# A change to a kernel

A Trainium2 kernel in raw Bass. Each change is traced through the code before it is run; then its result is given, and at the end why.

## The inputs

The reference program's inputs, by name, type and shape:

~~~text
L0_attn_a_hidden_states: float32 [16, 512, 128]
L0_attn_a_c_attn_w: float32 [128, 384]
L0_attn_a_c_attn_b: float32 [384]
L0_attn_a_c_proj_w: float32 [128, 128]
L0_attn_a_c_proj_b: float32 [128]
L0_attn_b_Wq: float32 [128, 128]
L0_attn_b_bq: float32 [128]
L0_attn_b_Wk: float32 [128, 128]
L0_attn_b_bk: float32 [128]
L0_attn_b_Wv: float32 [128, 128]
L0_attn_b_bv: float32 [128]
L0_attn_b_Wo: float32 [128, 128]
L0_attn_b_bo: float32 [128]
L0_ffn_w1_w: float32 [512, 128]
L0_ffn_w1_s: float32 [512]
L0_ffn_w2_w: float32 [512, 128]
L0_ffn_w2_s: float32 [512]
L0_ffn_h1_w: float32 [512, 512]
L0_ffn_h1_s: float32 [512]
L0_ffn_h2_w: float32 [512, 512]
L0_ffn_h2_s: float32 [512]
L0_ffn_w3_w: float32 [128, 512]
L0_ffn_w3_s: float32 [128]
~~~

## The kernel

This version passes the check below. Parts that the changes do not touch are left out, as marked.

~~~python
from contextlib import ExitStack
import concourse.bass as bass
# ... lines 3 to 8 stand in the diff
AX = mybir.AxisListType
P = 128
B = 16
S = 512
D = 128
H = 16
HD = D // H
T = S // P
F = 512
FT = F // P
EPS = 1e-5
FOCUS = 1.6
FOCUS_HEADS = 3
SCALE = float(HD) ** -0.5
PAIRS = H // 2
HALF = PAIRS // 2
GROUPS = H // 4
TERMS = 6
KROWS = TERMS * HD
AUG = 2
# ... lines 29 to 34 stand in the diff
    if isinstance(value, int) and value <= 0:
        return
    eng.wait_ge(sem, value)
def wait_apart(eng, s, sem, value):
    if isinstance(value, int):
        wait(eng, sem, value)
        return
    eng.wait_ge(sem, value)
    eng.sem_inc(s["waited"], 1)
def program(nc, a, out):
    ctx = ExitStack()
    with ctx:
        def sb(name, shape, dt=F32):
            return ctx.enter_context(nc.sbuf_tensor(name, shape, dt))
        def sem(name):
            return ctx.enter_context(nc.semaphore(name))
# ... lines 51 to 53 left out
        m["x"] = sb("x", [P, B, T, D])
        m["ident"] = sb("ident", [P, P])
        m["ident_b"] = sb("ident_b", [P, P], BF16)
        m["mask_q"] = sb("mask_q", [P, P], BF16)
        m["mask_k"] = sb("mask_k", [P, P], BF16)
        m["half"] = sb("half", [P, T])
        m["stats"] = sb("stats", [P, T, 6])
        m["mv"] = sb("mv", [P, T, 2])
# ... lines 62 to 110 stand in the diff
        m["d_den"] = dram("d_den", (4, GROUPS, S), F32)
        m["d_rden"] = dram("d_rden", (4, GROUPS, S), F32)
        setup(nc, ctx, sem, m, a)
        for stage in (lambda sem: attention(nc, sem, m, a, "a", causal=True),
                      lambda sem: ffn(nc, sem, m, a, "fa", None),
                      lambda sem: attention(nc, sem, m, a, "b", causal=False),
                      lambda sem: ffn(nc, sem, m, a, "fb", out)):
            own = []
            stage(lambda name: own.append(nc.alloc_semaphore(name=name)) or own[-1])
            nc.all_engine_barrier()
            nc.clear_and_free_semaphores(own)
            nc.all_engine_barrier()
def setup(nc, ctx, sem, m, a):
# ... lines 124 to 130 stand in the diff
            pool.memset(m["ident"][:], 0.0)
            pool.memset(m["ident_b"][:], 0.0)
            pool.memset(m["mask_q"][:], 0.0)
            pool.memset(m["mask_k"][:], 0.0).then_inc(ready, 1)
            pool.wait_ge(ready, 1)
            for name in ("ident", "ident_b"):
                pool.affine_select(out=m[name][:], in_=m[name][:], compare_op=ALU.not_equal, fill=1.0,
                                   base=0, pattern=[[-1, P]], channel_multiplier=1)
            pool.affine_select(out=m["mask_q"][:], in_=m["mask_q"][:], compare_op=ALU.is_ge, fill=MASKED,
                               base=0, pattern=[[1, P]], channel_multiplier=-1)
            pool.affine_select(out=m["mask_k"][:], in_=m["mask_k"][:], compare_op=ALU.is_ge, fill=MASKED,
                               base=0, pattern=[[-1, P]], channel_multiplier=1).then_inc(ready, 1)
            pool.wait_ge(ready, 2)
# ... lines 144 to 158 stand in the diff
                sp.dma_start(m["x"][:, lo:hi], a["x"][lo:hi].rearrange("b (t p) d -> p b t d", p=P))\
                    .then_inc(loaded, 16)
            sp.wait_ge(loaded, 64)
def norm_stats(dve, m, s, b, first=None):
    wait(dve, s["xhat"], b)
    if first is not None:
        first()
    for t in range(T):
        last = dve.bn_stats(m["stats"][:, t], m["x"][:, b, t, :])
    last.then_inc(s["stats"], 1)
    wait_apart(dve, s, s["stats"], b + 1)
    for t in range(T):
        last = dve.bn_aggr(m["mv"][:, t], m["stats"][:, t])
    last.then_inc(s["mv"], 1)
def norm_rstd(pool, m, s, b):
    wait_apart(pool, s, s["mv"], b + 1)
    pool.tensor_scalar(m["var"][:], m["mv"][:, :, 1], EPS, None, ALU.add).then_inc(s["var"], 1)
    pool.wait_ge(s["var"], b + 1)
    wait(pool, s["xhat"], b)
    pool.tensor_tensor(m["rstd"][:], m["var"][:], m["half"][:], ALU.pow).then_inc(s["rstd"], 1)
def norm_apply(dve, m, s, b):
    dve.wait_ge(s["rstd"], b + 1)
    wait(dve, s["xT_ps"], b)
    for t in range(T):
        last = dve.tensor_scalar(m["xhat"][:, t, :], m["x"][:, b, t, :], m["mv"][:, t, 0:1],
                                 m["rstd"][:, t:t + 1], ALU.subtract, ALU.mult)
    last.then_inc(s["xhat"], 1)
# ... lines 186 to 198 stand in the diff
    def pipeline(eng, step):
        for n in range(4):
            step(n, n % 2)
        with eng.Fori(2, B // 2) as i:
            step(2 * i, 0)
            step(2 * i + 1, 1)
        for n in range(B, B + 3):
            step(n, n % 2)
    def on(n, lag):
        return not isinstance(n, int) or 0 <= n - lag < B
# ... lines 209 to 212 left out
    def misc_free(pe, n, name):
        index, back = user[name], 0
        while True:
            index -= 1
            if index < 0:
                index, back = index + len(misc), back + 1
                if isinstance(n, int) and n - back < 0:
                    return
            before, lag = misc[index]
# ... lines 222 to 228 stand in the diff
            sp.dma_start(m["bias_col"][:], w["bias_col"]).then_inc(s["loads"], 16)
            for i, name in enumerate(("bias_v", "bias_o")):
                sp.dma_start(m["bias_row"][:, i, :], w[name].partition_broadcast(P)).then_inc(s["loads"], 16)
            if rotary:
                sp.dma_start(m["rope"][:], w["rope"].rearrange("n p t -> p n t")).then_inc(s["loads"], 16)
            else:
                sp.dma_start(m["focus"][:], a["focus"]).then_inc(s["focus"], 16)
            def aug(n, h, b, c):
                wait_apart(sp, s, s[f"nm_row{h}"], b + 1)
                sp.dma_start(m["d_nm"][h].rearrange("o c p t -> (o c p) t"), m["nm_rows"][:, h, :])\
                    .then_inc(s["nm_out"], 16)
                wait_apart(sp, s, s["nm_out"], count(32, b, 16 * (h + 1)))
                for o in range(2):
# ... lines 242 to 247 stand in the diff
                    b = n - 3
                    wait_apart(sp, s, s["o_raw"], count(GROUPS, b, GROUPS))
                    for g in range(4):
                        sp.dma_start(m["d_num"][:, g], m["o_raw"][32 * g:32 * g + HD]).then_inc(s["o_out"], 16)
                        sp.dma_start(m["d_den"][g:g + 1], m["o_raw"][32 * g + HD:32 * g + HD + 1])\
# ... lines 253 to 266 left out
                if on(n, 0):
                    b = n
                    for i, name in enumerate(("stored_q", "stored_k")):
# ... lines 270 to 272 left out
                        for o in range(2):
                            parts = m["parts"][64 * o:64 * (o + 1), i]
# ... lines 275 to 285 left out
                for h in range(2):
                    if on(n, 0):
                        b = n
                        wait_apart(sp, s, s["score"], count(4 * UNITS, b - 2, 2 * UNITS * (h + 1)))
                        for i, stack in enumerate((m["stack_q"][c], m["stack_k"][c])):
                            for o in range(2):
                                src = m["d_stack"][i, o].rearrange("t d p n -> (t d) p n")
                                sp.dma_start(stack[64 * o:64 * o + KROWS, HALF * h:HALF * (h + 1), :],
# ... lines 294 to 299 stand in the diff
            for c in range(2):
                last = pool.memset(m["v_aug"][c][:], 1.0)
            last.then_inc(s["ones"], 1)
            pool.wait_ge(s["loads"], 80 if rotary else 64)
            def step(n, c):
                if on(n, 2):
                    negated_max_parts(n - 2, 1)
                if on(n, 0):
# ... lines 308 to 312 left out
                    for i, name in enumerate(("q", "k")):
                        pool.wait_ge(s[name], b + 1)
                        wait_apart(pool, s, s["stored_q" if i == 0 else "stored_k"], count(96, b))
                        full, part = m["qf"][:, i], m["parts"][:, i]
                        pool.tensor_copy(part[:, 0], full).then_inc(s["qh"], 1)
                        pool.wait_ge(s["qh"], count(2, b, i + 1))
                        pool.tensor_tensor(m["rest"][:], full, part[:, 0], ALU.subtract).then_inc(s["qr"], 1)
                        wait_apart(pool, s, s["qr"], count(2, b, i + 1))
                        pool.tensor_copy(part[:, 1], m["rest"][:]).then_inc(s["qm"], 1)
                        pool.wait_ge(s["qm"], count(2, b, i + 1))
                        pool.tensor_tensor(part[:, 2], m["rest"][:], part[:, 1], ALU.subtract).then_inc(s["parts"], 1)
# ... lines 324 to 330 left out
                    pool.tensor_tensor(m["oT"][:], m["o_num"][:], m["o_rden"][:], ALU.mult).then_inc(s["oT"], 1)
                if on(n, 0):
# ... lines 333 to 335 left out
                    to, v = m["v_aug"][c], m["v"][:].rearrange("p t (h d) -> p t h d", h=H)
# ... lines 337 to 339 left out
                    pool.tensor_copy(to[:, :, lo:H, 0:HD], v[:, :, lo:H]).then_inc(s["v_aug"], 1)
            def negated_max_parts(b, h):
                pool.wait_ge(s["max"], count(MAXES, b, MAXES // 2 * (h + 1)))
                wait_apart(pool, s, s[f"nm_ps{h}"], b)
                full = m["negmax"][:, :, :, HALF * h:HALF * (h + 1)]
                parts = m["nm_parts"][:, :, h]
# ... lines 346 to 348 left out
            if causal:
                pool.wait_ge(s["focus"], 16)
                pool.wait_ge(s["ones"], 1)
                for c in range(2):
                    last = pool.tensor_copy(m["v_aug"][c][:, :, 0:FOCUS_HEADS, :],
                                            m["focus"][:].rearrange("p t (h o) -> p t h o", o=1)
                                            .broadcast_to([P, T, FOCUS_HEADS, 32]))
                last.then_inc(s["ones"], 1)
                pool.wait_ge(s["ones"], 2)
# ... lines 358 to 364 stand in the diff
                    wait(dve, s["parts"], count(2, b, i - 1))
                    dve.tensor_scalar(m["qf"][:, i], m["ps_misc"][:], m["bias_col"][:, i:i + 1],
                                      1.0 if i else SCALE, ALU.add, ALU.mult).then_inc(s[name], 1)
                    return
                dve.wait_ge(s[f"{name}_ps"], b + 1)
                wait(dve, s["parts"], count(2, b, i - 1))
                dve.scalar_tensor_tensor(out=m["qf"][:, i], in0=m["ps_misc"][:], scalar=m["bias_col"][:, i:i + 1],
# ... lines 372 to 375 left out
                dve.scalar_tensor_tensor(out=m["turned"][:], in0=m["ps_misc"][:],
                                         scalar=m["bias_col"][:, 2 + i:3 + i], in1=m["rope"][:, 2 * i + 1],
                                         op0=ALU.add, op1=ALU.mult).then_inc(s[f"{name}_turn"], 1)
                dve.wait_ge(s[f"{name}_turn"], b + 1)
                dve.wait_ge(s[f"{name}_main"], b + 1)
                dve.tensor_tensor(m["qf"][:, i], m["qf"][:, i], m["turned"][:], ALU.add).then_inc(s[name], 1)
# ... lines 382 to 387 left out
                dve.tensor_reduce(m["negmax"][:, t, :, p], m["ps_max"][:, 2 * (k % 2):2 * (k % 2) + 2, 0:keys],
                                  AX.X, ALU.max, negate=True).then_inc(s["max"], 1)
            def step(n, c):
                for u in range(UNITS):
# ... lines 392 to 410 left out
                    if on(n, 3):
                        b = n - 3
                        if u == 5:
                            dve.wait_ge(s["den"], count(16, b, 16))
                            wait(dve, s["rden_out"], count(16, b))
                            dve.reciprocal(m["rden"][:], m["den"][:]).then_inc(s["rden"], 1)
                        if u == SLOT["proj"] + 1:
                            dve.wait_ge(s["proj"], b + 1)
                            dve.wait_ge(s["biased"], b + 1)
                            dve.tensor_tensor(m["x"][:, b], m["ps_misc"][:].rearrange("p (t d) -> p t d", t=T),
                                              m["x"][:, b], ALU.add).then_inc(s["resid"], 1)
# ... lines 422 to 427 stand in the diff
            def nm_row(b, h):
                act.wait_ge(s[f"nm_ps{h}"], b + 1)
                wait(act, s["nm_out"], count(32, b - 1, 16 * (h + 1)))
                act.activation(m["nm_rows"][:, h, :], m["ps_misc"][0:16, 0:S // 2].bitcast(BF16), ACT.Copy)\
                    .then_inc(s[f"nm_row{h}"], 1)
            def group_out(b, G):
                act.wait_ge(s["pv"], count(UNITS, b, T * (G + 1)))
                wait(act, s["o_out"], count(128, b))
                act.activation(m["o_raw"][:, G], m["ps_out"][:], ACT.Copy).then_inc(s["o_raw"], 1)
            def step(n, c):
                for u in range(UNITS):
                    if u == SLOT["nm1"] + 1 and on(n, 2):
                        nm_row(n - 2, 1)
                    if u == SLOT["nm0"] + 1 and on(n, 1):
                        nm_row(n - 1, 0)
                    if u == SLOT["xT"] + 1 and on(n, 0):
                        act.wait_ge(s["xT_ps"], n + 1)
                        wait(act, s["v_ps"], n)
                        act.activation(m["xT"][:], m["ps_misc"][:], ACT.Copy).then_inc(s["xT"], 1)
                    for g in range(4):
                        if g == 2 and u == 1 and on(n, 3):
                            group_out(n - 3, GROUPS - 1)
                        if not on(n, 2):
                            continue
                        b = n - 2
                        if g == 2 and u % T == 1 and u > T:
                            group_out(b, u // T - 1)
                        if g == 0:
                            wait(act, s["pv"], count(UNITS, b, u - 1))
                        act.wait_ge(s["score"], count(4 * UNITS, b, 4 * u + g + 1))
# ... lines 458 to 463 stand in the diff
            pe.wait_ge(s["loads"], 80 if rotary else 64)
            def score(b, c, u, g):
                G, j = u // T, u % T
                p, o = 2 * G + g // 2, g % 2
                if g == 0 and u % (UNITS // 2) == 0:
                    h = u // (UNITS // 2)
                    pe.wait_ge(s[f"half{h}"], count(64, b, 64))
                    pe.wait_ge(s[f"aug{h}"], count(32, b, 32))
                wait(pe, s["prob"], count(4 * UNITS, b, 4 * u + g - 1))
                lo, rows = width(j), slice(64 * o, 64 * o + KROWS + AUG)
                last = pe.matmul(m["ps_score"][:, g % 2, 0:S - lo], m["stack_k"][c][rows, p, P * j:P * (j + 1)],
                                 m["stack_q"][c][rows, p, lo:S], start=True, stop=True)
                if causal:
                    last = pe.matmul(m["ps_score"][:, g % 2, 0:P], m["mask_k"][:], m["ident_b"][:],
                                     start=False, stop=True, skip_group_check=True)
                last.then_inc(s["score"], 1)
            def maxes(b, c, k):
                p, t = k // T, k % T
                if k % (MAXES // 2) == 0:
                    pe.wait_ge(s[f"half{k // (MAXES // 2)}"], count(64, b, 64))
                wait(pe, s["max"], count(MAXES, b, k - 1))
                keys = P * (t + 1) if causal else S
                for o in range(2):
                    rows = slice(64 * o, 64 * o + KROWS)
                    to = m["ps_max"][:, 2 * (k % 2) + o]
                    last = pe.matmul(to[:, 0:keys], m["stack_q"][c][rows, p, P * t:P * (t + 1)],
                                     m["stack_k"][c][rows, p, 0:keys], start=True, stop=True)
                if causal:
                    for o in range(2):
                        last = pe.matmul(m["ps_max"][:, 2 * (k % 2) + o, keys - P:keys], m["mask_q"][:],
                                         m["ident_b"][:], start=False, stop=True, skip_group_check=True)
                last.then_inc(s["max_ps"], 1)
# ... lines 496 to 520 left out
            def misc_work(n, u):
# ... lines 522 to 525 left out
                if u == SLOT["proj"] and on(n, 3):
                    pe.wait_ge(s["oT"], n - 3 + 1)
                    misc_free(pe, n, "resid")
                    for t in range(T):
                        last = pe.matmul(m["ps_misc"][:, P * t:P * (t + 1)], m["oT"][:, P * t:P * (t + 1)],
# ... lines 531 to 534 left out
                if u == SLOT["xT"]:
                    pe.wait_ge(s["xhat"], n + 1)
                    misc_free(pe, n, "xT")
                    for t in range(T):
                        last = pe.transpose(m["ps_misc"][:, P * t:P * (t + 1)], m["xhat"][:, t, :], m["ident"][:])
# ... lines 540 to 548 left out
                if u == SLOT["v"]:
                    misc_free(pe, n, "v")
                    for t in range(T):
                        last = pe.matmul(m["ps_misc"][:, P * t:P * (t + 1)], m["xT"][:, P * t:P * (t + 1)],
                                         m["weights"][:, W_V], start=True, stop=True)
                    last.then_inc(s["v_ps"], 1)
            def step(n, c):
                for u in range(UNITS):
# ... lines 557 to 710 stand in the diff
    return np.array([(4 * G + g) * HD + d for d in range(HD) for g in range(4) for G in range(GROUPS)])
def rope_tables():
    inv = np.float32(1.0) / np.float32(10000.0) ** (np.arange(0, HD, 2, dtype=np.float32) / np.float32(HD))
    theta = np.arange(S, dtype=np.float32)[:, None] * inv[None, :].astype(np.float32)
# ... lines 715 to 717 left out
    scale = np.float32(SCALE)
# ... lines 719 to 762 left out
~~~

## The check

Each version is built for the chip and then run in the instruction-level simulator with its race detector on. The run must end, and the outputs must be finite and agree with the reference within bounds. A version can fail by a data race, a semaphore race, a deadlock, NaN or inf, wrong values, a read of memory that it has not written, or a refusal by the build. The simulator fills memory that was never written with NaN and refuses most reads of bytes that still belong to an earlier tile.

## Change 1, to the kernel above

~~~diff
--- before.py
+++ after.py
@@ -3,6 +3,8 @@
 import numpy as np
 from concourse import mybir
 F32 = mybir.dt.float32
+F32R = mybir.dt.float32r
+I32 = mybir.dt.int32
 BF16 = mybir.dt.bfloat16
 ALU = mybir.AluOpType
 ACT = mybir.ActivationFunctionType
@@ -29,6 +31,9 @@
 UNITS = GROUPS * T
 MAXES = PAIRS * T
 MASKED = -1.0e30
+W_AT = {"a": 0, "b": F, "h1": 2 * F, "h2": 2 * F + FT * F, "out": 2 * F + 2 * FT * F}
+W_COLS = W_AT["out"] + FT * D
+W_PIECES = [("prob0", "h1", FT * F), ("prob1", "h2", FT * F), ("o_raw", "a", F), ("o_raw", "b", F), ("o_raw", "out", FT * D)]
 def count(per, b, more=0):
     return per * b + more
 def wait(eng, sem, value):
@@ -62,49 +67,17 @@
         m["var"] = sb("var", [P, T])
         m["rstd"] = sb("rstd", [P, T])
         m["xhat"] = sb("xhat", [P, T, D])
-        m["xT"] = sb("xT", [P, S])
-        m["weights"] = sb("weights", [P, 16, P])
-        m["bias_col"] = sb("bias_col", [P, 4])
-        m["bias_row"] = sb("bias_row", [P, 2, D])
-        m["rope"] = sb("rope", [P, 4, S])
-        m["stack_q"] = [sb(f"stack_q{c}", [P, PAIRS, S], BF16) for c in range(2)]
-        m["stack_k"] = [sb(f"stack_k{c}", [P, PAIRS, S], BF16) for c in range(2)]
-        m["v_aug"] = [sb(f"v_aug{c}", [P, T, H, 32]) for c in range(2)]
-        m["v"] = sb("v", [P, T, D])
-        m["qf"] = sb("qf", [P, 2, S])
-        m["turned"] = sb("turned", [P, S])
-        m["rest"] = sb("rest", [P, S])
-        m["parts"] = sb("parts", [P, 2, 3, S], BF16)
-        m["prob"] = [sb(f"prob{c}", [P, 4, S]) for c in range(2)]
-        m["negmax"] = sb("negmax", [P, T, 2, PAIRS])
-        m["nm_parts"] = sb("nm_parts", [P, T, 2, 2, 2, HALF], BF16)
-        m["nm_rows"] = sb("nm_rows", [2 * 2 * HALF, 2, S], BF16)
-        m["o_raw"] = sb("o_raw", [P, GROUPS, S])
-        m["den"] = sb("den", [P, H * S // P])
-        m["rden"] = sb("rden", [P, H * S // P])
-        m["o_num"] = sb("o_num", [P, S])
-        m["o_rden"] = sb("o_rden", [P, S])
-        m["oT"] = sb("oT", [P, S])
         ps = [ctx.enter_context(nc.psum_tensor(f"ps{i}", [P, 512], F32)) for i in range(2)]
         m["ps_misc"], m["ps_out"] = ps
         m["ps_score"] = ctx.enter_context(nc.psum_tensor("ps_score", [P, 2, 512], F32))
         m["ps_max"] = ctx.enter_context(nc.psum_tensor("ps_max", [P, 4, 512], F32))
         m["ps_hid"], m["ps_a"], m["ps_b"] = m["ps_score"], m["ps_max"][:, 0:2], m["ps_max"][:, 2:4]
         m["focus"] = sb("focus", [P, T, FOCUS_HEADS])
-        m["w_a"] = sb("w_a", [P, F])
-        m["w_b"] = sb("w_b", [P, F])
-        m["w_h1"] = sb("w_h1", [P, FT, F])
-        m["w_h2"] = sb("w_h2", [P, FT, F])
-        m["w_out"] = sb("w_out", [P, FT, D])
+        m["w_hi"] = sb("w_hi", [P, W_COLS], F32R)
+        m["w_lo"] = sb("w_lo", [P, W_COLS], F32R)
+        m["w_rest"] = sb("w_rest", [P, len(W_PIECES)])
         m["s_col"] = sb("s_col", [P, 4, FT])
-        m["s_half"] = sb("s_half", [P, FT])
-        m["s_gate"] = sb("s_gate", [P, FT])
         m["s3_row"] = sb("s3_row", [P, D])
-        m["tanh"] = sb("tanh", [P, 2, S])
-        m["ut"] = sb("ut", [P, 2, S])
-        m["h1"] = sb("h1", [P, FT, S])
-        m["h2"], m["h3"] = m["prob"]
-        m["y"] = sb("y", [P, T, D])
         m["d_stack"] = dram("d_stack", (2, 2, TERMS, HD, PAIRS, S), BF16)
         m["d_nm"] = dram("d_nm", (2, 2, 2, HALF, S), BF16)
         m["d_num"] = dram("d_num", (HD, 4, GROUPS, S), F32)
@@ -124,7 +97,7 @@
     ready = sem("setup_ready")
     loaded = sem("setup_loaded")
     m["waited"] = sem("waited")
-    m["ffn_loaded"], m["ffn_loads"] = sem("ffn_loaded"), 7 * 16
+    m["ffn_loaded"], m["ffn_loads"] = sem("ffn_loaded"), 2 * 16
     with nc.Block() as block:
         @block.gpsimd
         def _(pool):
@@ -144,15 +117,8 @@
         @block.vector
         def _(dve):
             dve.memset(m["half"][:], -0.5)
-            for c in range(2):
-                for o in range(2):
-                    dve.memset(m["stack_k"][c][64 * o + 32:64 * o + 64, :, :], 1.0)
         @block.sync
         def _(sp):
-            for name in ("w_a", "w_b"):
-                sp.dma_start(m[name][:], a[name]).then_inc(m["ffn_loaded"], 16)
-            for name in ("w_h1", "w_h2", "w_out"):
-                sp.dma_start(m[name][:], a[name].rearrange("(k p) f -> p k f", p=P)).then_inc(m["ffn_loaded"], 16)
             sp.dma_start(m["s_col"][:], a["s_col"]).then_inc(m["ffn_loaded"], 16)
             sp.dma_start(m["s3_row"][:], a["s3"].partition_broadcast(P)).then_inc(m["ffn_loaded"], 16)
             for lo, hi in ((0, 4), (4, 8), (8, 12), (12, 16)):
@@ -186,13 +152,39 @@
 def attention(nc, sem, m, a, tag, causal):
     w = a[tag]
     rotary = not causal
-    names = ("loads", "focus", "ones", "stats", "mv", "var", "rstd", "xhat", "biased", "xT_ps", "xT", "q_ps", "q_main", "qr_ps",
+    names = ("loads", "w_raw", "w_hi", "w_lo", "w_rest", "k_ones", "focus", "ones", "stats", "mv", "var", "rstd", "xhat", "biased", "xT_ps", "xT", "q_ps", "q_main", "qr_ps",
              "q_turn", "q", "k_ps", "k_main", "kr_ps", "k_turn", "k", "v_ps", "v", "v_aug", "qh", "qr", "qm", "parts", "stored_q", "stored_k",
              "half0", "half1", "max_ps", "max", "nmh", "nm", "nm_ps0", "nm_ps1", "nm_row0", "nm_row1",
              "nm_out", "aug0", "aug1", "score", "prob", "pv", "o_raw", "o_out", "den", "rden", "rden_out",
              "o_in", "r_in", "oT", "proj", "resid")
     s = {n: sem(f"{tag}_{n}") for n in names}
     s["waited"] = m["waited"]
+    own = ExitStack()
+    def sb(name, shape, dt=F32):
+        return own.enter_context(nc.sbuf_tensor(f"{tag}_{name}", shape, dt))
+    m["xT"] = sb("xT", [P, S])
+    m["weights"] = sb("weights", [P, 16, P])
+    m["bias_col"] = sb("bias_col", [P, 4])
+    m["bias_row"] = sb("bias_row", [P, 2, D])
+    m["rope"] = sb("rope", [P, 4, S])
+    m["stack_q"] = [sb(f"stack_q{c}", [P, PAIRS, S], BF16) for c in range(2)]
+    m["stack_k"] = [sb(f"stack_k{c}", [P, PAIRS, S], BF16) for c in range(2)]
+    m["v_aug"] = [sb(f"v_aug{c}", [P, T, H, 32]) for c in range(2)]
+    m["v"] = sb("v", [P, T, D])
+    m["qf"] = sb("qf", [P, 2, S])
+    m["turned"] = sb("turned", [P, S])
+    m["rest"] = sb("rest", [P, S])
+    m["parts"] = sb("parts", [P, 2, 3, S], BF16)
+    m["prob"] = [sb(f"prob{c}", [P, 4, S]) for c in range(2)]
+    m["negmax"] = sb("negmax", [P, T, 2, PAIRS])
+    m["nm_parts"] = sb("nm_parts", [P, T, 2, 2, 2, HALF], BF16)
+    m["nm_rows"] = sb("nm_rows", [2 * 2 * HALF, 2, S], BF16)
+    m["o_raw"] = sb("o_raw", [P, GROUPS, S])
+    m["den"] = sb("den", [P, H * S // P])
+    m["rden"] = sb("rden", [P, H * S // P])
+    m["o_num"] = sb("o_num", [P, S])
+    m["o_rden"] = sb("o_rden", [P, S])
+    m["oT"] = sb("oT", [P, S])
     W_Q, W_K, W_V, W_QR, W_KR, W_O = range(6)
     def width(j):
         return P * j if causal else 0
@@ -222,7 +214,14 @@
             if on(n - back if isinstance(n, int) else n, lag):
                 pe.wait_ge(s[before], n - back - lag + 1)
                 return
-    with nc.Block() as block:
+    def raw(i):
+        place, name, cols = W_PIECES[i]
+        k = cols // (D if name == "out" else F)
+        if place == "o_raw":
+            at = cols * (i - 2)
+            return m["o_raw"][:].rearrange("p g t -> p (g t)")[:, at:at + cols].rearrange("p (k f) -> p k f", k=k)
+        return m["prob"][i][:]
+    with own, nc.Block() as block:
         @block.sync
         def _(sp):
             sp.dma_start(m["weights"][:, 0:6, :], w["w"].rearrange("n k m -> k n m")).then_inc(s["loads"], 16)
@@ -242,6 +241,8 @@
                     sp.dma_start(m["stack_q"][c][64 * o + KROWS:64 * o + KROWS + AUG, HALF * h:HALF * (h + 1), :],
                                  m["d_nm"][h, o]).then_inc(s[f"aug{h}"], 16)
             def step(n, c):
+                if isinstance(n, int) and n == 0:
+                    sp.wait_ge(s["k_ones"], 1)
                 if on(n, 2):
                     aug(n, 1, n - 2, c)
                 if on(n, 3):
@@ -294,6 +295,10 @@
                                              src[:, HALF * h:HALF * (h + 1), :]).then_inc(s[f"half{h}"], 16)
                     if h == 0 and on(n, 1):
                         aug(n, 0, n - 1, 1 - c)
+            if causal:
+                for i, (place, name, cols) in enumerate(W_PIECES):
+                    sp.dma_start(raw(i), a["w_" + name].rearrange("(k p) f -> p k f", p=P))\
+                        .then_inc(s["w_raw"], 16)
             pipeline(sp, step)
         @block.gpsimd
         def _(pool):
@@ -358,7 +363,23 @@
             pipeline(pool, step)
         @block.vector
         def _(dve):
+            for c in range(2):
+                for o in range(2):
+                    last = dve.memset(m["stack_k"][c][64 * o + 32:64 * o + 64, :, :], 1.0)
+            last.then_inc(s["k_ones"], 1)
             dve.wait_ge(s["loads"], 80 if rotary else 64)
+            def split_weights():
+                dve.wait_ge(s["w_raw"], 16 * len(W_PIECES))
+                for i, (_, name, cols) in enumerate(W_PIECES):
+                    at = slice(W_AT[name], W_AT[name] + cols)
+                    full = raw(i).rearrange("p k f -> p (k f)")
+                    dve.tensor_copy(m["w_hi"][:, at], full).then_inc(s["w_hi"], 1)
+                    dve.wait_ge(s["w_hi"], i + 1)
+                    dve.tensor_tensor(m["w_lo"][:, at], full, m["w_hi"][:, at].bitcast(F32), ALU.subtract)\
+                        .then_inc(s["w_lo"], 1)
+                    dve.wait_ge(s["w_lo"], i + 1)
+                    dve.tensor_reduce(m["w_rest"][:, i:i + 1], m["w_lo"][:, at].bitcast(F32), AX.X, ALU.max,
+                                      apply_absolute_value=True).then_inc(s["w_rest"], 1)
             def project(b, name, i):
                 if not rotary:
                     dve.wait_ge(s[f"{name}_ps"], b + 1)
@@ -422,6 +443,8 @@
                     if on(n, 1):
                         max_of(n - 1, 2 * u)
                         max_of(n - 1, 2 * u + 1)
+                if causal and isinstance(n, int) and n == 0:
+                    split_weights()
             pipeline(dve, step)
         @block.scalar
         def _(act):
@@ -458,6 +481,8 @@
                         lo = width(u % T)
                         act.activation(m["prob"][u % 2][:, g, lo:S], m["ps_score"][:, g % 2, 0:S - lo], ACT.Exp)\
                             .then_inc(s["prob"], 1)
+            if causal:
+                act.wait_ge(s["w_rest"], len(W_PIECES))
             pipeline(act, step)
         @block.tensor
         def _(pe):
@@ -557,154 +582,232 @@
                     if on(n, 2):
                         score(n - 2, c, u, 0)
                         score(n - 2, c, u, 1)
-                    if on(n, 1):
-                        maxes(n - 1, 1 - c, 2 * u)
-                    if on(n, 2):
-                        score(n - 2, c, u, 2)
-                    if on(n, 1):
-                        maxes(n - 1, 1 - c, 2 * u + 1)
-                    if on(n, 2):
-                        score(n - 2, c, u, 3)
                     if u == 0 and on(n, 3):
                         weigh(n - 3, 1 - c, UNITS - 1)
                     if u > 0 and on(n, 2):
                         weigh(n - 2, c, u - 1)
+                    if on(n, 2):
+                        score(n - 2, c, u, 2)
+                        score(n - 2, c, u, 3)
+                    if on(n, 1):
+                        maxes(n - 1, 1 - c, 2 * u)
+                        maxes(n - 1, 1 - c, 2 * u + 1)
                     misc_work(n, u)
             pipeline(pe, step)
 SLOT = {"nm1": 1, "xT": 2, "q": 3, "qr": 4, "k": 5, "kr": 6, "v": 7, "nm0": 9, "proj": 13}
 def ffn(nc, sem, m, a, tag, out):
-    names = ("halved", "stats", "mv", "var", "rstd", "xhat", "xT_ps", "xT", "a_ps", "b_ps", "tanh", "ut", "h1",
-             "l2_ps", "h2", "l3_ps", "h3", "y_ps", "y", "resid", "stored")
+    names = ("halved", "flag", "stats", "mv", "var", "rstd", "xhat", "xT_ps", "xT_hi", "xT", "a_ps", "b_ps",
+             "tanh", "ut", "h1f", "h1_hi", "h1", "l2_ps", "h2f", "h2_hi", "h2", "l3_ps", "h3f", "h3_hi", "h3",
+             "y_ps", "y", "resid", "stored")
     s = {n: sem(f"{tag}_{n}") for n in names}
     s["waited"] = m["waited"]
-    def pipeline(eng, step):
-        step(0)
-        step(1)
-        with eng.Fori(2, B) as n:
-            step(n)
-        step(B)
-    def first(n):
-        return not isinstance(n, int) or n < B
-    def second(n):
-        return not isinstance(n, int) or n > 0
-    with nc.Block() as block:
-        @block.sync
-        def _(sp):
-            def step(n):
-                if second(n):
-                    wait_apart(sp, s, s["resid"], n)
-                    sp.dma_start(out[n - 1].rearrange("(t p) d -> p t d", p=P), m["x"][:, n - 1])\
-                        .then_inc(s["stored"], 16)
-            if out is not None:
-                pipeline(sp, step)
-                sp.wait_ge(s["stored"], 16 * B)
-        @block.gpsimd
-        def _(pool):
-            pipeline(pool, lambda n: norm_rstd(pool, m, s, n) if first(n) else None)
-        @block.vector
-        def _(dve):
-            dve.wait_ge(m["ffn_loaded"], m["ffn_loads"])
-            dve.tensor_scalar(m["s_half"][:], m["s_col"][:, 0], 0.5, None, ALU.mult).then_inc(s["halved"], 1)
-            dve.wait_ge(s["halved"], 1)
-            dve.tensor_tensor(m["s_gate"][:], m["s_half"][:], m["s_col"][:, 1], ALU.mult).then_inc(s["halved"], 1)
-            dve.wait_ge(s["halved"], 2)
-            def step(n):
-                if first(n):
-                    norm_stats(dve, m, s, n)
-                    norm_apply(dve, m, s, n)
+    with ExitStack() as own:
+        def sb(name, shape, dt=F32):
+            return own.enter_context(nc.sbuf_tensor(f"{tag}_{name}", shape, dt))
+        xT = sb("xT", [P, 2, S], F32R)
+        tanh, ut, h1f = (sb(name, [P, 2, S]) for name in ("tanh", "ut", "h1f"))
+        hf = {2: sb("h2f", [P, 2, S]), 3: sb("h3f", [P, 2, S])}
+        h = {k: sb(f"h{k}", [P, 2, FT, S], F32R) for k in (1, 2, 3)}
+        y = sb("y", [P, T, D])
+        s_half, s_gate = sb("s_half", [P, FT]), sb("s_gate", [P, FT])
+        flags, flag_f, flag = sb("flags", [P, 1]), sb("flag_f", [1, 1]), sb("flag", [1, 1], I32)
+        w_hi, w_lo = m["w_hi"], m["w_lo"]
+        def pipeline(eng, step):
+            for n in range(3):
+                step(n)
+            with eng.Fori(3, B - 1) as n:
+                step(n)
+            for n in range(B - 1, B + 2):
+                step(n)
+        def on(n, lag):
+            return not isinstance(n, int) or 0 <= n - lag < B
+        with nc.Block() as block:
+            @block.sync
+            def _(sp):
+                def step(n):
+                    if on(n, 2):
+                        wait_apart(sp, s, s["resid"], n - 1)
+                        sp.dma_start(out[n - 2].rearrange("(t p) d -> p t d", p=P), m["x"][:, n - 2])\
+                            .then_inc(s["stored"], 16)
+                if out is not None:
+                    pipeline(sp, step)
+                    sp.wait_ge(s["stored"], 16 * B)
+            @block.gpsimd
+            def _(pool):
+                def low(b, k):
                     for f in range(FT):
-                        dve.wait_ge(s["tanh"], count(FT, n, f + 1))
-                        dve.scalar_tensor_tensor(out=m["ut"][:, f % 2], in0=m["tanh"][:, f % 2], scalar=1.0,
-                                                 in1=m["ps_a"][:, f % 2], op0=ALU.add, op1=ALU.mult)\
-                            .then_inc(s["ut"], 1)
-                        dve.wait_ge(s["ut"], count(FT, n, f + 1))
-                        dve.wait_ge(s["b_ps"], count(FT, n, f + 1))
+                        pool.wait_ge(s[f"h{k}_hi"], count(FT, b, f + 1))
+                        pool.tensor_tensor(h[k][:, 1, f], hf[k][:, f % 2], h[k][:, 0, f], ALU.subtract)\
+                            .then_inc(s[f"h{k}"], 1)
+                def step(n):
+                    if on(n, 1):
+                        low(n - 1, 2)
+                    if on(n, -1):
+                        norm_rstd(pool, m, s, n + 1)
+                    if on(n, 1):
+                        low(n - 1, 3)
+                norm_rstd(pool, m, s, 0)
+                pipeline(pool, step)
+            @block.vector
+            def _(dve):
+                dve.wait_ge(m["ffn_loaded"], m["ffn_loads"])
+                dve.tensor_scalar(s_half[:], m["s_col"][:, 0], 0.5, None, ALU.mult).then_inc(s["halved"], 1)
+                dve.wait_ge(s["halved"], 1)
+                dve.tensor_tensor(s_gate[:], s_half[:], m["s_col"][:, 1], ALU.mult)
+                dve.tensor_reduce(flags[:], m["w_rest"][:], AX.X, ALU.max).then_inc(s["halved"], 1)
+                dve.wait_ge(s["flag"], 1)
+                dve.tensor_reduce(flag_f[:], m["ps_misc"][0:1, 0:P], AX.X, ALU.max).then_inc(s["halved"], 1)
+                dve.wait_ge(s["halved"], 3)
+                dve.tensor_scalar(flag[:], flag_f[:], 0.0, None, ALU.is_gt).then_inc(s["halved"], 1)
+                norm_stats(dve, m, s, 0)
+                norm_apply(dve, m, s, 0)
+                def gated(n, f):
+                    dve.wait_ge(s["tanh"], count(FT, n, f + 1))
+                    dve.scalar_tensor_tensor(out=ut[:, f % 2], in0=tanh[:, f % 2], scalar=1.0,
+                                             in1=m["ps_a"][:, f % 2], op0=ALU.add, op1=ALU.mult)\
+                        .then_inc(s["ut"], 1)
+                    dve.wait_ge(s["ut"], count(FT, n, f + 1))
+                    dve.wait_ge(s["b_ps"], count(FT, n, f + 1))
+                    dve.scalar_tensor_tensor(out=h1f[:, f % 2], in0=m["ps_b"][:, f % 2],
+                                             scalar=s_gate[:, f:f + 1], in1=ut[:, f % 2],
+                                             op0=ALU.mult, op1=ALU.mult).then_inc(s["h1f"], 1)
+                    dve.wait_ge(s["h1f"], count(FT, n, f + 1))
+                    if f == 0:
+                        wait(dve, s["l2_ps"], count(FT, n))
+                    dve.tensor_copy(h[1][:, 0, f], h1f[:, f % 2]).then_inc(s["h1_hi"], 1)
+                    dve.wait_ge(s["h1_hi"], count(FT, n, f + 1))
+                    dve.tensor_tensor(h[1][:, 1, f], h1f[:, f % 2], h[1][:, 0, f], ALU.subtract)\
+                        .then_inc(s["h1"], 1)
+                def step(n):
+                    if on(n, 0):
+                        dve.wait_ge(s["xT_hi"], n + 1)
+                        dve.tensor_tensor(xT[:, 1], m["ps_misc"][:], xT[:, 0], ALU.subtract).then_inc(s["xT"], 1)
+                    if on(n, 2):
+                        b = n - 2
+                        wait(dve, s["resid"], b)
+                        dve.wait_ge(s["y_ps"], b + 1)
+                        dve.tensor_tensor(y[:], m["ps_out"][:].rearrange("p (t d) -> p t d", t=T),
+                                          m["s3_row"][:].rearrange("p (o d) -> p o d", o=1)
+                                          .broadcast_to([P, T, D]), ALU.mult).then_inc(s["y"], 1)
+                        dve.wait_ge(s["y"], b + 1)
+                        dve.tensor_tensor(m["x"][:, b], y[:], m["x"][:, b], ALU.add).then_inc(s["resid"], 1)
+                    if on(n, -1):
+                        norm_stats(dve, m, s, n + 1)
+                    if on(n, 0):
+                        gated(n, 0)
+                        gated(n, 1)
+                    if on(n, -1):
+                        norm_apply(dve, m, s, n + 1)
+                    if on(n, 0):
+                        gated(n, 2)
+                        gated(n, 3)
+                pipeline(dve, step)
+            @block.scalar
+            def _(act):
+                act.wait_ge(s["halved"], 2)
+                def gelu(b, k, reader):
+                    for f in range(FT):
+                        act.wait_ge(s[f"l{k}_ps"], count(FT, b, f + 1))
+                        wait(act, s[f"h{k}"], count(FT, b, f - 1))
+                        act.activation(hf[k][:, f % 2], m["ps_hid"][:, f % 2], ACT.Gelu,
+                                       scale=m["s_col"][:, k, f:f + 1]).then_inc(s[f"h{k}f"], 1)
+                        act.wait_ge(s[f"h{k}f"], count(FT, b, f + 1))
                         if f == 0:
-                            wait(dve, s["l2_ps"], count(FT, n))
-                        dve.scalar_tensor_tensor(out=m["h1"][:, f], in0=m["ps_b"][:, f % 2],
-                                                 scalar=m["s_gate"][:, f:f + 1], in1=m["ut"][:, f % 2],
-                                                 op0=ALU.mult, op1=ALU.mult).then_inc(s["h1"], 1)
-                if second(n):
-                    b = n - 1
-                    wait(dve, s["resid"], b)
-                    dve.wait_ge(s["y_ps"], b + 1)
-                    dve.tensor_tensor(m["y"][:], m["ps_out"][:].rearrange("p (t d) -> p t d", t=T),
-                                      m["s3_row"][:].rearrange("p (o d) -> p o d", o=1).broadcast_to([P, T, D]),
-                                      ALU.mult).then_inc(s["y"], 1)
-                    dve.wait_ge(s["y"], b + 1)
-                    dve.tensor_tensor(m["x"][:, b], m["y"][:], m["x"][:, b], ALU.add).then_inc(s["resid"], 1)
-            pipeline(dve, step)
-        @block.scalar
-        def _(act):
-            act.wait_ge(s["halved"], 2)
-            def gelu(b, ps, col, to, done, src, reader):
-                for f in range(FT):
-                    act.wait_ge(s[src], count(FT, b, f + 1))
-                    if f == 0:
-                        wait(act, s[reader], b if reader == "y_ps" else count(FT, b))
-                    act.activation(m[to][:, f], m[ps][:, f % 2], ACT.Gelu, scale=m["s_col"][:, col, f:f + 1])\
-                        .then_inc(s[done], 1)
-            def step(n):
-                if second(n):
-                    gelu(n - 1, "ps_hid", 2, "h2", "h2", "l2_ps", "l3_ps")
-                if first(n):
-                    act.wait_ge(s["xT_ps"], n + 1)
-                    wait(act, s["b_ps"], count(FT, n))
-                    act.activation(m["xT"][:], m["ps_misc"][:], ACT.Copy).then_inc(s["xT"], 1)
-                if second(n):
-                    gelu(n - 1, "ps_hid", 3, "h3", "h3", "l3_ps", "y_ps")
-                if first(n):
-                    for f in range(FT):
-                        act.wait_ge(s["a_ps"], count(FT, n, f + 1))
-                        wait(act, s["ut"], count(FT, n, f - 1))
-                        act.activation(m["tanh"][:, f % 2], m["ps_a"][:, f % 2], ACT.Tanh,
-                                       scale=m["s_half"][:, f:f + 1]).then_inc(s["tanh"], 1)
-            pipeline(act, step)
-        @block.tensor
-        def _(pe):
-            pe.wait_ge(m["ffn_loaded"], m["ffn_loads"])
-            def layer(b, w, src, ready, done, freed):
-                for f in range(FT):
-                    freed(f)
-                    for k in range(FT):
-                        if f == 0:
-                            pe.wait_ge(s[ready], count(FT, b, k + 1))
-                        last = pe.matmul(m["ps_hid"][:, f % 2], m[w][:, k, P * f:P * (f + 1)], m[src][:, k],
-                                         start=(k == 0), stop=(k == FT - 1))
-                    last.then_inc(s[done], 1)
-            def step(n):
-                if second(n):
-                    b = n - 1
-                    layer(b, "w_h1", "h1", "h1", "l2_ps",
-                          lambda f: wait(pe, s["h3"], count(FT, b, f - 2)) if f < 2
-                          else pe.wait_ge(s["h2"], count(FT, b, f - 1)))
-                if first(n):
-                    pe.wait_ge(s["xhat"], n + 1)
-                    wait(pe, s["xT"], n)
-                    for t in range(T):
-                        last = pe.transpose(m["ps_misc"][:, P * t:P * (t + 1)], m["xhat"][:, t, :], m["ident"][:])
-                    last.then_inc(s["xT_ps"], 1)
-                if second(n):
-                    layer(b, "w_h2", "h2", "h2", "l3_ps",
-                          lambda f: pe.wait_ge(s["h2"], count(FT, b, f + 3)) if f < 2
-                          else pe.wait_ge(s["h3"], count(FT, b, f - 1)))
-                if first(n):
-                    pe.wait_ge(s["xT"], n + 1)
-                    for f in range(FT):
-                        for name, done, reader in (("a", "a_ps", "ut"), ("b", "b_ps", "h1")):
+                            wait(act, s[reader], b if reader == "y_ps" else count(FT, b))
+                        act.activation(h[k][:, 0, f], hf[k][:, f % 2], ACT.Copy).then_inc(s[f"h{k}_hi"], 1)
+                def gate(n, f):
+                    act.wait_ge(s["a_ps"], count(FT, n, f + 1))
+                    wait(act, s["ut"], count(FT, n, f - 1))
+                    act.activation(tanh[:, f % 2], m["ps_a"][:, f % 2], ACT.Tanh, scale=s_half[:, f:f + 1])\
+                        .then_inc(s["tanh"], 1)
+                def step(n):
+                    if on(n, 0):
+                        act.wait_ge(s["xT_ps"], n + 1)
+                        wait(act, s["b_ps"], count(FT, n))
+                        act.activation(xT[:, 0], m["ps_misc"][:], ACT.Copy).then_inc(s["xT_hi"], 1)
+                    if on(n, 1):
+                        gelu(n - 1, 2, "l3_ps")
+                    if on(n, 0):
+                        gate(n, 0)
+                        gate(n, 1)
+                    if on(n, 1):
+                        gelu(n - 1, 3, "y_ps")
+                    if on(n, 0):
+                        gate(n, 2)
+                        gate(n, 3)
+                pipeline(act, step)
+            @block.tensor
+            def _(pe):
+                pe.wait_ge(m["ffn_loaded"], m["ffn_loads"])
+                pe.wait_ge(s["halved"], 2)
+                pe.transpose(m["ps_misc"][0:1, 0:P], flags[:], m["ident"][:]).then_inc(s["flag"], 1)
+                pe.wait_ge(s["halved"], 4)
+                has_low = pe.value_load(flag[:], min_val=0, max_val=1)
+                def program_of(whole):
+                    weights = (w_hi, w_lo) if whole else (w_hi,)
+                    def product(to, cols, moving, first, last):
+                        pairs = [(w, part) for w in weights for part in range(2)]
+                        for i, (w, part) in enumerate(pairs):
+                            mm = pe.matmul(to, w[:, cols], moving(part), start=first and i == 0,
+                                           stop=last and i == len(pairs) - 1)
+                        return mm
+                    def layer(b, k, freed):
+                        for f in range(FT):
+                            freed(f)
+                            for i in range(FT):
+                                if f == 0:
+                                    pe.wait_ge(s[f"h{k - 1}"], count(FT, b, i + 1))
+                                at = W_AT[f"h{k - 1}"] + F * i + P * f
+                                mm = product(m["ps_hid"][:, f % 2], slice(at, at + P),
+                                             lambda part: h[k - 1][:, part, i], i == 0, i == FT - 1)
+                            mm.then_inc(s[f"l{k}_ps"], 1)
+                    def gates(n, f):
+                        for name, done, reader in (("a", "a_ps", "ut"), ("b", "b_ps", "h1f")):
                             wait(pe, s[reader], count(FT, n, f - 1))
-                            pe.matmul(m[f"ps_{name}"][:, f % 2], m[f"w_{name}"][:, P * f:P * (f + 1)], m["xT"][:],
-                                      start=True, stop=True).then_inc(s[done], 1)
-                if second(n):
-                    wait(pe, s["y"], b)
-                    for t in range(T):
-                        for k in range(FT):
-                            if t == 0:
-                                pe.wait_ge(s["h3"], count(FT, b, k + 1))
-                            last = pe.matmul(m["ps_out"][:, P * t:P * (t + 1)], m["h3"][:, k, P * t:P * (t + 1)],
-                                             m["w_out"][:, k], start=(k == 0), stop=(k == FT - 1))
-                    last.then_inc(s["y_ps"], 1)
-            pipeline(pe, step)
+                            at = W_AT[name] + P * f
+                            product(m[f"ps_{name}"][:, f % 2], slice(at, at + P), lambda part: xT[:, part],
+                                    True, True).then_inc(s[done], 1)
+                    def step(n):
+                        b = n - 1
+                        if on(n, 0):
+                            pe.wait_ge(s["xhat"], n + 1)
+                            wait(pe, s["xT"], n)
+                            for t in range(T):
+                                mm = pe.transpose(m["ps_misc"][:, P * t:P * (t + 1)], m["xhat"][:, t, :],
+                                                  m["ident"][:])
+                            mm.then_inc(s["xT_ps"], 1)
+                        if on(n, 2):
+                            wait(pe, s["y"], n - 2)
+                            for i in range(FT):
+                                pe.wait_ge(s["h3"], count(FT, n - 2, i + 1))
+                            for t in range(T):
+                                for i in range(FT):
+                                    pairs = [(w, part) for w in weights for part in range(2)]
+                                    for q, (w, part) in enumerate(pairs):
+                                        mm = pe.matmul(m["ps_out"][:, P * t:P * (t + 1)],
+                                                       h[3][:, part, i, P * t:P * (t + 1)],
+                                                       w[:, W_AT["out"] + D * i:W_AT["out"] + D * (i + 1)],
+                                                       start=(i == 0 and q == 0),
+                                                       stop=(i == FT - 1 and q == len(pairs) - 1))
+                            mm.then_inc(s["y_ps"], 1)
+                        if on(n, 1):
+                            layer(b, 2, lambda f: wait(pe, s["h3f"], count(FT, b, f - 2)) if f < 2
+                                  else pe.wait_ge(s["h2f"], count(FT, b, f - 1)))
+                        if on(n, 0):
+                            pe.wait_ge(s["xT"], n + 1)
+                            gates(n, 0)
+                            gates(n, 1)
+                        if on(n, 1):
+                            layer(b, 3, lambda f: pe.wait_ge(s["h2f"], count(FT, b, f + 3)) if f < 2
+                                  else pe.wait_ge(s["h3f"], count(FT, b, f - 1)))
+                        if on(n, 0):
+                            gates(n, 2)
+                            gates(n, 3)
+                    pipeline(pe, step)
+                with pe.If(has_low):
+                    program_of(True)
+                with pe.Else():
+                    program_of(False)
 def rows_of_heads():
     return np.array([(2 * p + o) * HD + d for o in range(2) for d in range(HD) for p in range(PAIRS)])
 def rows_of_output():
~~~

### Trace

1. The hunks, in order.
   - Header: F32R, I32, `W_AT`, `W_COLS` and `W_PIECES`.
   - `program`: attention buffers move out of the permanent set, ffn weights become `w_hi`/`w_lo`, and `w_rest` is new.
   - `setup`: `ffn_loads` drops from 7*16 to 2*16; the `stack_k` memsets and five weight DMAs go.
   - `attention` head: six new semaphores, buffers on an `own` stack, `raw(i)` views of `prob` and `o_raw`.
   - sync: a `k_ones` wait, and five DMAs into `raw(i)` on `w_raw`.
   - vector: `stack_k` memsets, `split_weights`, and its call at the end of step 0.
   - scalar: a wait on `w_rest` before `pipeline(act, step)`.
   - tensor: `weigh` now stands between the score pairs, and `maxes` come last.
   - `ffn`: rewritten with hi/lo operands, three-deep pipelining, and `pe.If(has_low)`.

2. Indices. `W_AT` is a 0, b 512, h1 1024, h2 3072, out 5120. `W_COLS` is 5120 + 512 = 5632. In `raw`, pieces 0 and 1 take the whole of `prob[0]` and `prob[1]`, 4 x 512 each. Pieces 2, 3 and 4 take `o_raw` columns 0:512, 512:1024 and 1024:1536 of 2048. For "out", `k` is 512 // 128 = 4. The views are disjoint and inside their tensors.

3. Does the space fit? Permanent bytes per partition: x 32768, identities and masks 1280, small norm buffers 176, xhat 2048, focus 48, `w_hi` + `w_lo` 2 * 22528 = 45056, `w_rest` 20, s_col 64, s3_row 512, about 81972. Attention: the stacks and `v_aug` 3 * 16384 = 49152, `prob` 16384, weights and rope 16384, `o_raw` 8192, the rest 28688, so 118800. Together they make 200772. The Trainium skill gives about 208 KiB usable, 212992 bytes. The ffn set is smaller (h 49152, about 76 KB in all). Space closes, apart from the left-out lines 51 to 53.

4. Removed `stack_k` memsets: who writes the ones before the matmul reads them? The vector block writes them and `last.then_inc(s["k_ones"], 1)` follows. Sync holds at `sp.wait_ge(s["k_ones"], 1)` on entering step 0, before any DMA into the stacks. `KROWS` is 48, so those DMAs overlap rows 32:48, and that wait orders them.

5. `w_raw`: five DMAs of 16 make 80, and `dve.wait_ge(s["w_raw"], 16 * len(W_PIECES))` waits for 80, the full total. The chain inside `split_weights` waits `w_hi` at i+1 and `w_lo` at i+1. Every read follows its writer's wait.

6. Who protects the raw bytes in `prob` and `o_raw` from the Exp and copy writes of the scalar engine? The wait `act.wait_ge(s["w_rest"], len(W_PIECES))` does, because 5 arrives only after the last reduction. The protection holds. The price is where the wait stands: before `pipeline(act, step)`, so before all of the scalar engine's step 0.

7. What does that wait hold back? In step 0 (n = 0), at u = 3, the scalar engine does `act.wait_ge(s["xT_ps"], n + 1)`, then `act.activation(m["xT"][:], m["ps_misc"][:], ACT.Copy).then_inc(s["xT"], 1)`. This is the printed writer of `m["xT"]` for batch 0. So xT(0) is not written until `w_rest` is 5.

8. When does `w_rest` reach 5? Only `split_weights` increments it, and its call `if causal and isinstance(n, int) and n == 0: split_weights()` is indented outside `for u in range(UNITS)`. The vector engine must therefore finish all 16 units of step 0 first.

9. Does the vector engine's step 0 need xT(0)? `project` begins with `dve.wait_ge(s[f"{name}_ps"], b + 1)`; for q, batch 0, that is `q_ps` >= 1. That count comes from a projection of `m["xT"]` on TensorE. The call of `project` is in left-out lines 392 to 410, so its batch lag has to be found from what is printed.

10. Could `project` run one step late, leaving step 0 free of it? All the small products share the one bank `ps_misc`: xT at slot 2, q at 3, k at 5, v at 7. `misc_free(pe, n, "v")` waits for an earlier user of that bank to be drained. With q and k of batch n drained only in step n+1, TensorE in step n would stop before v at u = 7. The vector engine could not then finish step n, because `max_of(n - 1, 2 * u)` for u from 7 up needs maxes that TensorE issues after u = 7. That would have hung the starting kernel in every middle trip, for example n = 5. The starting kernel ran to its end, so q(n) and k(n) are drained in the vector engine's step n. For n = 0 that is step 0.

11. The cycle, by value. TensorE transposes xhat(0) into `ps_misc` and sets `xT_ps` = 1. The scalar engine stands at `w_rest` >= 5 with `w_rest` = 0. TensorE has no xT(0), so `q_ps` stays 0. The vector engine stands in `project(0, "q", 0)` at `q_ps` >= 1. `split_weights` lies behind that wait on the same queue, so `w_rest` stays 0. The Trainium skill's page on hangs lists an unsatisfiable set of dependencies or semaphore waits as one cause of a hang.

12. Could another engine break it? GpSimd in step 0 waits `s["q"]` >= 1, which the vector engine would post. Sync gets its raw DMAs out and then needs parts or scores. Neither posts `w_rest` or writes xT. The cycle stands on every schedule.

13. Reordered `weigh` on TensorE. At u = 5, `weigh(b, 4)` opens group 1 and presumably needs `o_raw` of group 0 (lines 496 to 520 are left out). The scalar engine calls `group_out(b, 0)` at u = 5, g = 2, ahead of its score wait for g = 2. From TensorE it needs only scores 0 and 1, already issued, and pv of 4. No second cycle shows here.

14. `ffn`. `halved` counts 1 for `s_half`, 2 for `flags`, 3 for `flag_f` and 4 for `flag`; TensorE waits 2, then 4. `w_rest` is filled in the first attention stage. TensorE and the other blocks step n from 0 to B+1 alike. `h1` mixes F32 and F32R inputs on the vector engine, and `low` does so on GpSimd; both are 4-byte SBUF operands. The Trainium skill does not say that the builder refuses this mix, nor that `value_load` on TensorE is refused. A refusal stays possible but nothing printed shows one.

15. Weighing. The certain fault is the cycle of steps 7 to 12, met in step 0 of the first attention stage, before any ffn work. A refusal of F32R operands or of the branch would come earlier but has no support in the code. The forecast is a deadlock: the scalar engine waits for `w_rest`, while the vector engine waits for a projection that needs the scalar engine's xT copy.

Verdict before the run: it deadlocks (chance of passing: 5 in 100).

### Result

The version deadlocked.

~~~text
DeadlockException: Deadlock detected!
simulate(): machine quiescent with 28 timeline(s) still parked — deadlock:
  core 0 I-1010: parked on SemWait { wait: SyncWait { sync_type: semaphore, id: 120, ant_name: Some("a_q_ps"), wait_mode: sem_ge_imm, wait_value: Some(1), wait_reg: None }, receive_overhead_ns: 7 }
  core 0 I-111: parked on SemWait { wait: SyncWait { sync_type: semaphore, id: 136, ant_name: Some("a_parts"), wait_mode: sem_ge_imm, wait_value: Some(1), wait_reg: None }, receive_overhead_ns: 0 }
  core 0 I-1839: parked on SemWait { wait: SyncWait { sync_type: semaphore, id: 108, ant_name: Some("a_w_rest"), wait_mode: sem_ge_imm, wait_value: Some(5), wait_reg: None }, receive_overhead_ns: 4 }
[cut]
~~~

## Trying a fix

Step 11 found it: `a_w_rest` at 5 is the scalar engine's early wait, `a_q_ps` at 1 the vector engine's; `a_parts` at 1 is likely sync, downstream. The list is cut. The wait belongs at step 2, before the first `prob` or `o_raw` write.

~~~diff
--- before.py
+++ after.py
@@ -459,4 +459,6 @@
                 act.activation(m["o_raw"][:, G], m["ps_out"][:], ACT.Copy).then_inc(s["o_raw"], 1)
             def step(n, c):
+                if causal and isinstance(n, int) and n == 2:
+                    act.wait_ge(s["w_rest"], len(W_PIECES))
                 for u in range(UNITS):
                     if u == SLOT["nm1"] + 1 and on(n, 2):
@@ -482,6 +484,4 @@
                         act.activation(m["prob"][u % 2][:, g, lo:S], m["ps_score"][:, g % 2, 0:S - lo], ACT.Exp)\
                             .then_inc(s["prob"], 1)
-            if causal:
-                act.wait_ge(s["w_rest"], len(W_PIECES))
             pipeline(act, step)
         @block.tensor
~~~

The scalar engine now writes xT(0) in step 0, so the vector engine can reach `split_weights`. Exp and `group_out` first run in step 2, still behind all five reductions; step 2 is unrolled, so the wait is issued once. No buffer or count is added. The rewritten `ffn` has not yet run: its mixed dtypes, its branch and its numerical bounds could hide a second fault, but its printed waits show no cycle. Chance of passing: 80 in 100.

The patched version passed the check.

The run confirms the cure in the simulator; the patched version was not run on a chip. Moving the wait to step 2 lets the scalar engine make the xT(0) copy that the vector engine needs before it reaches the weight split, and keeps all five reductions ahead of the first `prob` and `o_raw` writes. It gives up no part of the change. The rewritten `ffn` passed along with the rest, though no run tested it alone. The reading of `a_parts` as sync rests on left-out lines.

## Why change 1 failed

The rule that decides comes from the code: a wait must not precede, on its queue, work that its own increments depend on. Before the change `prob` and `o_raw` held no raw weights, so the scalar engine entered its pipeline without such a wait. By the code, a chip's engines would wait in the same cycle, and the Trainium skill's page on hangs names unsatisfiable semaphore waits as a cause of hangs (not run).

The trace in hindsight. The forecast was right. Steps 7, 8 and 11 decided it. Step 1 counts six new attention semaphores, but the diff adds five: `w_raw`, `w_hi`, `w_lo`, `w_rest` and `k_ones`; nothing rests on that count. One number in step 10 is false: "for u from 7 up". TensorE calls `maxes` before `misc_work(n, u)`, so maxes 14 and 15 precede v at u = 7. A stop there starves `max_of` from u = 8, and the argument survives. Steps 9 and 10 rested on left-out lines, an inference that the parked projection wait confirms; step 13 leaned on left-out lines too. The patched version keeps the buffers, the F32R operands, the branch and the TensorE order. Its pass settles the doubts of steps 3, 13 and 14 for build and simulator. The sums of step 3 recount correctly.

To carry over. When a wait is added to an engine's queue, trace whether the work that posts it needs anything that engine does later on the same queue. If the wait guards a borrowed buffer, find the first step in which that engine really writes the buffer.
